# Splitting the zeroing of the count table between GpSimd and VectorE, regrouping the own-row store semaphores, and loading the output bias earlier

A Trainium2 kernel in raw Bass, reviewed for correctness before it was run.

## The reference

~~~python
import numpy as np
import jax
import jax.numpy as jnp
def _softmax(x, axis=-1):
    return jax.nn.softmax(x, axis=axis)
def _gelu(x):
    return jax.nn.gelu(x, approximate=True)
def _silu(x):
    return jax.nn.silu(x)
def _sigmoid(x):
    return jax.nn.sigmoid(x)
def _layernorm(x, axis=-1, eps=1e-05):
    m = jnp.mean(x, axis=axis, keepdims=True)
    v = jnp.var(x, axis=axis, keepdims=True)
    return (x - m) / jnp.sqrt(v + eps)
def _scatter_add(tgt, idx, src, axis=0):
    return tgt.at[idx].add(src)
def _segment_sum(src, seg, n):
    return jax.ops.segment_sum(src, seg, n)
kernel_name = 'mk_gnn_preln_d1_gnn_r8_da53ee'
def setup_inputs(seed: int=0):
    np.random.seed(seed)
    _w = jnp.asarray
    def _rec_inputs():
        import jax
        import jax.numpy as jnp
        _gk = jax.random.key(seed)
        x = -0.000202 + 1 * jax.random.normal(jax.random.fold_in(_gk, 1), (6250, 128), jnp.float32)
        src = jax.random.randint(jax.random.fold_in(_gk, 2), (200000,), 0, 6250, jnp.int32)
        dst = jnp.minimum((6250 * jax.random.uniform(jax.random.fold_in(_gk, 3), (200000,)) ** 2.0).astype(jnp.int32), 49999)
        _o = jnp.argsort(dst, stable=True)
        src = src[_o]
        dst = dst[_o]
        return (x, src, dst)
    x, src, dst = _rec_inputs()
    def _L0_gnn_setup():
        import jax, jax.numpy as jnp
        import numpy as np
        N_NODES = 6250
        N_EDGES = 50000
        IN_DIM = 128
        HIDDEN = 128
        OUT_DIM = 128
        MIX = 4
        def _gelu(x):
            return jax.nn.gelu(x, approximate=False)
        key = jax.random.key(seed)
        ks = jax.random.split(key, 8)
        X = jax.random.normal(ks[0], (N_NODES, IN_DIM), dtype=jnp.float32)
        edge_index = jax.random.randint(ks[1], (2, N_EDGES), 0, N_NODES, dtype=jnp.int64)
        s = lambda fan_in: 1.0 / np.sqrt(fan_in)
        W1 = jax.random.uniform(ks[2], (HIDDEN, IN_DIM), jnp.float32, -s(IN_DIM), s(IN_DIM))
        b1 = jax.random.uniform(ks[3], (HIDDEN,), jnp.float32, -s(IN_DIM), s(IN_DIM))
        WA = jax.random.uniform(ks[4], (HIDDEN, HIDDEN), jnp.float32, -s(HIDDEN), s(HIDDEN))
        WB = jax.random.uniform(ks[5], (MIX, HIDDEN), jnp.float32, -s(HIDDEN), s(HIDDEN))
        W2 = jax.random.uniform(ks[6], (OUT_DIM, 2 * HIDDEN), jnp.float32, -s(2 * HIDDEN), s(2 * HIDDEN))
        b2 = jax.random.uniform(ks[7], (OUT_DIM,), jnp.float32, -s(2 * HIDDEN), s(2 * HIDDEN))
        return {'X': X, 'edge_index': edge_index, 'W1': W1, 'b1': b1, 'WA': WA, 'WB': WB, 'W2': W2, 'b2': b2}
    _L0_gnn_all = _L0_gnn_setup()
    _L0_gnn_in = {k: v for k, v in _L0_gnn_all.items() if k in ('W1', 'b1', 'WA', 'WB', 'W2', 'b2')}
    del _L0_gnn_all
    return {'x': x, 'src': src, 'dst': dst, 'L0_gnn_W1': _L0_gnn_in['W1'], 'L0_gnn_b1': _L0_gnn_in['b1'], 'L0_gnn_WA': _L0_gnn_in['WA'], 'L0_gnn_WB': _L0_gnn_in['WB'], 'L0_gnn_W2': _L0_gnn_in['W2'], 'L0_gnn_b2': _L0_gnn_in['b2']}
def reference(x, src, dst, L0_gnn_W1, L0_gnn_b1, L0_gnn_WA, L0_gnn_WB, L0_gnn_W2, L0_gnn_b2):
    import jax
    import jax.numpy as jnp
    def _L0_gnn_ref(X, edge_index, W1, b1, WA, WB, W2, b2):
        import jax, jax.numpy as jnp
        import numpy as np
        N_NODES = 6250
        N_EDGES = 50000
        IN_DIM = 128
        HIDDEN = 128
        OUT_DIM = 128
        MIX = 4
        def _gelu(x):
            return jax.nn.gelu(x, approximate=False)
        num_nodes = X.shape[0]
        H = _gelu(X @ W1.T + b1)
        src, dst = (edge_index[0], edge_index[1])
        X_src = H[src]
        W_tar = _gelu(X_src @ WA.T) @ WB.T
        cross = X_src[:, :, None] * W_tar[:, None, :]
        agg = jax.ops.segment_sum(cross, dst, num_segments=num_nodes)
        agg = _gelu(agg)
        out_edge = jnp.einsum('ehm,em->eh', agg[dst], W_tar)
        ones = jnp.ones((src.shape[0],), X.dtype)
        cnt = jax.ops.segment_sum(ones, dst, num_segments=num_nodes)
        agg_node = jax.ops.segment_sum(out_edge, dst, num_segments=num_nodes)
        agg_node = agg_node / jnp.maximum(cnt, 1.0)[:, None]
        feat = _gelu(jnp.concatenate([agg_node, H], axis=1))
        out = feat @ W2.T + b2
        return out
    edge_index = jnp.stack([src, dst])
    h = jnp.maximum(_layernorm(x, axis=-1), 0.0)
    x = x + _L0_gnn_ref(h, edge_index, L0_gnn_W1, L0_gnn_b1, L0_gnn_WA, L0_gnn_WB, L0_gnn_W2, L0_gnn_b2)
    return x
_drawn_inputs = setup_inputs
def setup_inputs(seed=0):
    import zlib
    import numpy as np
    out = dict(_drawn_inputs(seed))
    spreads = {}
    factors = {'L0_gnn_b1': 6.811, 'L0_gnn_WA': 8.0, 'L0_gnn_WB': 8.0}
    for name, (base, spread) in spreads.items():
        noise = np.random.default_rng([zlib.crc32(name.encode()), seed]).standard_normal(out[name].shape)
        drawn = base * np.exp(spread * noise) if base else spread * noise
        out[name] = jnp.asarray(drawn.astype(out[name].dtype))
    for name, factor in factors.items():
        out[name] = (out[name] * factor).astype(out[name].dtype)
    return out
~~~

## The kernel before

This version passed the check below.

Parts that the change does not touch are left out, as marked.

~~~python
import concourse.bass as bass
from concourse import mybir
from contextlib import ExitStack
from functools import partial
P = 128
N = 6250
E = 200000
D = 128
MIX = 4
NT = -(-N // P)
NCH = -(-NT // 4)
G = 2
GPS = 7
U = GPS * G
STEPS = -(-E // (P * U))
ET = STEPS * U
NG = ET // G
GP = 112
GC = NG // GP
W = 24
PASSES = -(-N // W)
NACC = N + W
MS = 3
ROW = D + MIX
RS = ROW + 1
PAD_DST = 1 << 20
CG = 4
CT = NT * CG * G
CN = 416
CW = 8
AW = CN + CW
PL = MIX + 1
SPL = 3
WROWS = MIX * SPL
EXACT = 256
AB = 7
NAB = NT // AB
S1 = NT
S2 = PL * NAB
assert CT + (S1 + S2) * U == ET and NAB * AB == NT and AB <= GPS
EPS = 1e-5
RSQRT_BITS = 0x5F3759DF
assert NG == GP * GC and NACC >= NT * P
def gnn_kernel(nc, x, src_e, dst_e, dst_g, w1t, b1, wat, wbt, w2t, b2, out):
    f32 = mybir.dt.float32
    i32 = mybir.dt.int32
    i16 = mybir.dt.int16
    bf16 = mybir.dt.bfloat16
    f16 = mybir.dt.float16
    ALU = mybir.AluOpType
    ACT = mybir.ActivationFunctionType
    AX = mybir.AxisListType
    ctx = ExitStack()
    with ctx:
        def sb(name, shape, dt=f32):
            return ctx.enter_context(nc.sbuf_tensor(name, shape, dt))
        def sem(name):
            return ctx.enter_context(nc.semaphore(name))
        table = nc.dram_tensor("node_table", [NT * P, ROW], f32, kind="Internal").ap()
        parts = nc.dram_tensor("product_parts", [PL, NT, P, SPL * P], bf16, kind="Internal").ap()
        own = nc.dram_tensor("own_part", [P, NT, D], f32, kind="Internal").ap()
        most_d = nc.dram_tensor("largest_counts", [P], f32, kind="Internal").ap()
        sums_d = nc.dram_tensor("mix_sums", [MIX + 1, NT * P], f32, kind="Internal").ap()
        weights_d = nc.dram_tensor("mix_weights", [WROWS, NT * P], bf16, kind="Internal").ap()
        bounds = nc.dram_tensor("window_bounds", [2, NG], i32, kind="Internal").ap()
        counts = sb("counts", [P, NT, AW], bf16)
        x_sb = counts[:, :, :].rearrange("p a n -> p (a n)").bitcast(f32)[:, 0:NT * D]\
            .rearrange("p (a d) -> p a d", d=D)
        words = counts[:, :, :].rearrange("p a n -> p (a n)").bitcast(f32)
        def behind_x(at, size):
            return words[:, NT * D + at:NT * D + at + size]
        ident = behind_x(0, P)
        w1_sb = behind_x(P, D)
        wa_sb = behind_x(P + D, D)
        w2b_sb = behind_x(P + 2 * D, D)
        b2_sb = behind_x(P + 3 * D, D)
        rstd = behind_x(P + 4 * D, NT)
        mv = behind_x(P + 4 * D + NT, 2 * NT).rearrange("p (a s) -> p a s", s=2)
        weights = behind_x(0, NT * P // 2).bitcast(bf16)[0:WROWS, :]
        sums_n = behind_x(NT * P // 2, PL * NT).rearrange("p (m a) -> p m a", m=PL)
        acc = sb("acc", [P, PL, NACC])
        accs = acc[0:PL, MIX, :]
        edges = sb("edges", [P, 2, ET], i32)
        src_i, dst_i = edges[:, 0, :], edges[:, 1, :]
        dloc = dst_i.bitcast(f32)
        gmin = sb("gmin", [GP, GC], i32)
        gmax = sb("gmax", [GP, GC], i32)
        gspan = sb("gspan", [GP, GC], i32)
# ... lines 89 to 140 left out
        ps = ctx.enter_context(nc.psum_tensor("ps", [P, 8, 512], f32))
        XQ = [0, 4, 12, 20, 28, 36, 44, NT]
        XP = len(XQ) - 1
        ld_x = [sem(f"ld_x{i}") for i in range(XP)]
        ld_w = sem("ld_w")
        ld_b2 = sem("ld_b2")
        ld_src = sem("ld_src")
        ld_dst = sem("ld_dst")
        ld_dstg = sem("ld_dstg")
        consts = sem("consts")
        zeroed = sem("zeroed")
        chosen = sem("chosen")
        dve = sem("dve_chain")
# ... lines 154 to 173 left out
        added = sem("added")
        own_stored = [sem(f"own_stored{i}") for i in range(2)]
        own_loaded = [sem(f"own_loaded{i}") for i in range(4)]
        marks_ready = sem("marks_ready")
# ... lines 178 to 278 left out
        def scatter_step(v, tile, group, n, between):
            def masks(j):
                for t in range(G):
                    s = G * j + t
                    v.wait_ge(gathered[s], 16 * n + 16)
                    last = nc.vector.scalar_tensor_tensor(
                        mask[:, j % MS, t, :, :], iota[:, :, :], dloc[:, bass.ds(tile + s, 1)],
                        ring[:, s, D:D + MIX + 1][:, :, None].to_broadcast([P, MIX + 1, W]),
                        ALU.is_equal, ALU.mult)
                last.then_inc(masks_ready, 1)
# ... lines 289 to 309 left out
        def add_counts(v, i, g, starts):
            v.wait_ge(counted, CG * i + g + 1)
            v.wait_ge(counts_added, CG * i + g + 1)
            at = counts[:, :, bass.ds(starts[g], CW)]
            nc.vector.tensor_tensor(at, at, ps[:, 3 + g % 2, 0:NT * CW].rearrange("p (a w) -> p a w", w=CW),
                                    ALU.add).then_inc(counts_added, 1)
# ... lines 316 to 326 left out
                pe.wait_ge(prod_ready, t - 2)
            for b in range(2):
                last = nc.tensor.matmul(ps[:, 2 * (t % 3) + b, 0:P * len(tiles(c))], choose[:, 2 * h + b, :],
                                        weights[:, P * 4 * c:P * 4 * c + P * len(tiles(c))], start=True, stop=True)
            last.then_inc(spread, 1)
        def node_rows(pe, c):
            if c >= 2:
                pe.wait_ge(h_copied, c - 1)
            pe.wait_ge(gu_ready, c + 1)
            for j in range(len(tiles(c))):
                nc.tensor.transpose(ps[:, 4 + c % 2, P * j:P * j + P], ht[c % 3][:, P * j:P * j + P], ident)
            if c > 0:
                pe.wait_ge(t_copied, c)
            for j in range(len(tiles(c))):
                m = MIX * j
                last = nc.tensor.matmul(ps[:, 6, m:m + MIX], gu[c % 2][:, P * j:P * j + P],
                                        wb_sb[:, :], start=True, stop=True)
            last.then_inc(rows_ready, 1)
            if c > 0:
                pe.wait_ge(own_added, c)
            pe.wait_ge(gh_ready, c + 1)
            for j in range(len(tiles(c))):
                last = nc.tensor.matmul(ps[:, 7, P * j:P * j + P], gh[c % 2][:, P * j:P * j + P], w2b_sb,
                                        start=True, stop=True)
            last.then_inc(own_ready, 1)
        def sum_step(pe, n, between):
            for j in range(GPS):
                pe.wait_ge(masks_ready, GPS * n + j + 1)
                o = ps[:, j % MS, :]
                for t in range(G):
                    nc.tensor.matmul(o[:, 0:MIX * W], ring[:, G * j + t, 0:D],
                                     mask[:, j % MS, t, 0:MIX, :], start=(t == 0), stop=(t == G - 1))
                for t in range(G):
                    last = nc.tensor.matmul(o[0:PL, MIX * W:(MIX + 1) * W], ring[:, G * j + t, D:RS],
                                            mask[:, j % MS, t, MIX, :], start=(t == 0), stop=(t == G - 1))
                last.then_inc(group_summed, 1)
                if j in between:
                    between[j]()
        def count(pe, i, g):
            pe.wait_ge(hots_ready, CG * i + g + 1)
            for t in range(G):
                last = nc.tensor.matmul(ps[:, 3 + g % 2, 0:NT * CW], hot_b[:, g % 2, t, :], hot_a[:, g % 2, t, :],
                                        start=(t == 0), stop=(t == G - 1))
            last.then_inc(counted, 1)
        def general_path(eng, step):
            eng.wait_ge(flag_ready, 1)
            flagged = eng.value_load(flag[0:1, 0:1], min_val=0, max_val=1)
            with eng.If(flagged >= 1):
                widest = eng.value_load(span[0:1, 0:1], min_val=0, max_val=N)
                with eng.Fori(0, PASSES) as q:
                    with eng.If(widest >= q * W):
                        with eng.Fori(0, STEPS) as i:
                            step(eng, i, S1 + S2 + q * STEPS + i)
        def table_stored(eng):
            eng.wait_ge(row_stored[0], 16 * ((NCH + 1) // 2))
            eng.wait_ge(row_stored[1], 16 * (NCH // 2))
        def load_parts(sp_, m0, m1):
            with sp_.Fori(m0, m1) as m:
                with sp_.Fori(0, NAB) as ab:
                    sp_.wait_ge(multiplied, NAB * m + ab + 1)
                    sp_.dma_start(cbuf.rearrange("p a s d -> p a (s d)"),
                                  parts[bass.ds(m, 1), bass.ds(AB * ab, AB), :, :]
                                  .rearrange("m a p x -> p (m a) x")).then_inc(cbuf_loaded, 16)
        def store(sp_, c):
            k = len(tiles(c))
            sp_.wait_ge(res_ready, c + 1)
            sp_.dma_start(out[:, 4 * c:4 * c + k, :], res[:, c % 2, 0:k, :]).then_inc(res_stored[c % 2], 16)
        @block.sync
        def _(sp_):
            sp_.dma_start(x_sb[:, XQ[0]:XQ[1], :], x[:, XQ[0]:XQ[1], :]).then_inc(ld_x[0], 16)
            sp_.dma_start(x_sb[:, XQ[1]:XQ[2], :], x[:, XQ[1]:XQ[2], :]).then_inc(ld_x[1], 16)
            for t, a in ((w1_sb, w1t), (wa_sb, wat), (wb_sb[:, :], wbt)):
                sp_.dma_start(t, a).then_inc(ld_w, 16)
            sp_.dma_start(w2a_sb[:, :], w2t[:, 0, :]).then_inc(ld_w, 16)
            sp_.dma_start(w2b_sb, w2t[:, 1, :]).then_inc(ld_w, 16)
            sp_.dma_start(b1_sb[:, :], b1).then_inc(ld_w, 16)
            sp_.dma_start(dstg, dst_g).then_inc(ld_dstg, 16)
            for q in range(2, XP):
                sp_.dma_start(x_sb[:, XQ[q]:XQ[q + 1], :], x[:, XQ[q]:XQ[q + 1], :]).then_inc(ld_x[q], 16)
            sp_.dma_start(dst_i, dst_e).then_inc(ld_dst, 16)
            sp_.dma_start(src_i, src_e).then_inc(ld_src, 16)
            sp_.dma_start(b2_sb, b2.to_broadcast([P, D])).then_inc(ld_b2, 16)
            sp_.wait_ge(bounds_ready, 1)
            sp_.dma_start(bounds[0, :].rearrange("(p c) -> p c", c=GC), gmin[:, :]).then_inc(st_bounds, 16)
            sp_.dma_start(bounds[1, :].rearrange("(p c) -> p c", c=GC), gspan[:, :]).then_inc(st_bounds, 16)
            sp_.wait_ge(st_bounds, 32)
            sp_.dma_start(base_b, bounds[0:1, :].to_broadcast([P, NG])).then_inc(ld_base, 16)
            sp_.dma_start(spans, bounds[1:2, :]).then_inc(ld_base, 16)
            for c in range(NCH):
                k = len(tiles(c))
                sp_.wait_ge(h_copied, c + 1)
                sp_.wait_ge(t_copied, c + 1)
                sp_.dma_start(table[cols(c), :].rearrange("(a p) d -> p a d", p=P),
                              row[:, c % 2, 0:k, :]).then_inc(row_stored[c % 2], 16)
                sp_.wait_ge(own_added, c + 1)
                sp_.dma_start(own[:, 4 * c:4 * c + k, :], x_sb[:, 4 * c:4 * c + k, :])\
                    .then_inc(own_stored[c % 2], 16)
            sp_.sem_inc(parts_free, 1)
            table_stored(sp_)
            sp_.wait_ge(marks_ready, 1)
            sp_.dma_start(crow, table[0:P, :]).then_inc(crow_loaded, 16)
            with sp_.Fori(1, NT) as i:
                sp_.wait_ge(products_made, i)
                sp_.dma_start(crow, table[bass.ds(P * i, P), :]).then_inc(crow_loaded, 16)
                sp_.wait_ge(part_lo, i)
                sp_.dma_start(parts[:, bass.ds(i - 1, 1), :, :].rearrange("m a p x -> p (m a) x"),
                              c3.rearrange("p m s d -> p m (s d)")).then_inc(parts_stored, 16)
                sp_.wait_ge(parts_stored, 16 * i)
                sp_.sem_inc(parts_free, 1)
            sp_.wait_ge(part_lo, NT)
            sp_.dma_start(parts[:, NT - 1, :, :].rearrange("m p x -> p m x"),
                          c3.rearrange("p m s d -> p m (s d)")).then_inc(parts_stored, 16)
            sp_.wait_ge(parts_stored, 16 * NT)
            load_parts(sp_, 0, 1)
            sp_.wait_ge(most_ready, 1)
            sp_.dma_start(most_d.rearrange("(p a) -> p a", a=1), most_p[:, :]).then_inc(most_stored, 16)
            sp_.wait_ge(most_stored, 16)
            sp_.dma_start(most_r, most_d.rearrange("(a p) -> a p", a=1)).then_inc(most_loaded, 16)
            load_parts(sp_, 1, PL)
            sp_.wait_ge(edges_done, 1)
            sp_.wait_ge(multiplied, S2 + 1)
            sp_.dma_start(sums_d, accs[:, 0:NT * P]).then_inc(sums_stored, 16)
            sp_.wait_ge(sums_stored, 16)
            sp_.dma_start(sums_n, sums_d.rearrange("r (p a) -> p r a", a=NT)).then_inc(sums_loaded, 16)
            for q in range(4):
                a = slice(16 * q, min(16 * q + 16, NT))
                sp_.dma_start(x_sb[:, a, :], own[:, a, :]).then_inc(own_loaded[q], 16)
            sp_.wait_ge(weights_ready, 1)
            sp_.dma_start(weights_d.rearrange("r (p a) -> p r a", a=NT),
                          parts_n.rearrange("p m s a -> p (m s) a")).then_inc(weights_stored, 16)
            sp_.wait_ge(weights_stored, 16)
            sp_.dma_start(weights, weights_d).then_inc(weights_loaded, 16)
            for c in range(NCH):
                store(sp_, c)
            sp_.wait_ge(res_stored[0], 16 * ((NCH + 1) // 2))
            sp_.wait_ge(res_stored[1], 16 * (NCH // 2))
        @block.gpsimd
        def _(pool):
            pool.memset(ident, 0.0).then_inc(consts, 1)
            pool.iota(iota[:, :, :], [[0, MIX + 1], [1, W]], base=0, channel_multiplier=0,
                      allow_small_or_imprecise_dtypes=True).then_inc(consts, 1)
            pool.iota(iota_a[:, :], [[1, NT * CW]], base=0, channel_multiplier=0,
                      allow_small_or_imprecise_dtypes=True).then_inc(consts, 1)
            pool.iota(iota_b[:, :], [[1, P]], base=0, channel_multiplier=0,
                      allow_small_or_imprecise_dtypes=True).then_inc(consts, 1)
            pool.wait_ge(consts, 4)
            pool.affine_select(out=ident, in_=ident, compare_op=ALU.not_equal, fill=1.0,
                               base=0, pattern=[[-1, P]], channel_multiplier=1).then_inc(consts, 1)
            pool.memset(ring[:, :, ROW:RS], 1.0).then_inc(consts, 1)
            pool.memset(zero[:, :], 0.0).then_inc(consts, 1)
            clear = [acc[:, m, NACC * q // 3:NACC * (q + 1) // 3] for m in (*range(MIX - 1), MIX) for q in range(3)]
            assert len(clear) == NCH - 1
            for c in range(NCH):
                if c == 0:
                    pool.wait_ge(ld_b2, 16)
                else:
                    pool.memset(clear[c - 1], 0.0).then_inc(zeroed, 1)
                k = len(tiles(c))
                pool.wait_ge(z_ready, c + 1)
                pool.tensor_tensor(x_sb[:, 4 * c:4 * c + k, :], x_sb[:, 4 * c:4 * c + k, :],
                                   b2_sb[:, None, :].to_broadcast([P, k, D]), ALU.add).then_inc(b2_added, 1)
            pool.sem_inc(group_summed, GPS)
            for first in (added, counts_added, rest_made, multiplied, product_added):
                pool.sem_inc(first, 1)
            table_stored(pool)
            with pool.Fori(0, S1 + S2) as i:
                gather_step(pool, i)
            general_path(pool, lambda eng, i, n: gather_step(eng, n))
            pool.wait_ge(counted, S1 * CG)
            pool.memset(choose[:, :, :], 1.0).then_inc(chosen, 1)
            pool.wait_ge(chosen, 1)
            pool.affine_select(out=choose[:, :, :], in_=choose[:, :, :], compare_op=ALU.is_ge, fill=0.0,
                               base=0, pattern=[[-SPL, MIX], [0, P]], channel_multiplier=1).then_inc(chosen, 1)
            pool.wait_ge(chosen, 2)
            pool.affine_select(out=choose[:, :, :], in_=choose[:, :, :], compare_op=ALU.is_ge, fill=0.0,
                               base=SPL - 1, pattern=[[SPL, MIX], [0, P]], channel_multiplier=-1).then_inc(chosen, 1)
            for c in range(NCH):
                pool.wait_ge(prod_ready, 2 * c + 2)
                pool.tensor_tensor(acc[:, 0:2, cols(c)], acc[:, 0:2, cols(c)], acc[:, 2:4, cols(c)],
                                   ALU.add).then_inc(pair_ready, 1)
        @block.scalar
        def _(act):
            def normalise(c):
                act.wait_ge(stats_ready, x_part(c) + 1)
                if c >= 2:
                    act.wait_ge(zt_ready, c - 1)
                for j, a in enumerate(tiles(c)):
                    last = nc.scalar.activation(z[c % 2][:, j, :], x_sb[:, a, :], ACT.Identity,
                                                scale=rstd[:, a:a + 1], bias=mv[:, a, 0:1])
                last.then_inc(z_ready, 1)
            normalise(0)
            act.wait_ge(ld_w, 96)
            for c in range(NCH + 3):
                if c + 1 < NCH:
                    normalise(c + 1)
                if c < NCH:
                    k = P * len(tiles(c))
                    act.wait_ge(zt_ready, c + 1)
                    if c >= 2:
                        act.wait_ge(h_ready, c - 1)
                    nc.scalar.activation(hn[c % 2][:, 0:k], ps[:, c % 2, 0:k], ACT.Relu).then_inc(hn_ready, 1)
                if 1 <= c < NCH + 1:
                    b = c - 1
                    k = P * len(tiles(b))
                    act.wait_ge(h_ready, b + 1)
                    if b >= 3:
                        act.wait_ge(rows_ready, b - 2)
                    nc.scalar.activation(ht[b % 3][:, 0:k], ps[:, 2, 0:k], ACT.Gelu, bias=b1_sb[:, :])\
                        .then_inc(ht_ready, 1)
                if 2 <= c < NCH + 2:
                    b = c - 2
                    k = P * len(tiles(b))
                    act.wait_ge(u_ready, b + 1)
                    if b >= 2:
                        act.wait_ge(own_ready, b - 1)
                    nc.scalar.activation(gu[b % 2][:, 0:k], ps[:, 3, 0:k], ACT.Gelu).then_inc(gu_ready, 1)
                    nc.scalar.activation(gh[b % 2][:, 0:k], ht[b % 3][:, 0:k], ACT.Gelu).then_inc(gh_ready, 1)
                if c >= 3:
                    h_rows(act, c - 3)
            act.wait_ge(ld_src, 16)
            act.wait_ge(marks_ready, 1)
            nc.scalar.activation(cf[:, MIX, :], iota_b[:, :], ACT.Copy, scale=0.0).then_inc(plane_set, 1)
            act.wait_ge(plane_set, 1)
            nc.scalar.activation(cf[:, MIX, MIX:PL], ring[:, 0, ROW:RS], ACT.Copy).then_inc(plane_set, 1)
            act.wait_ge(plane_set, 2)
            def split_step(i):
                for j in range(GPS):
                    index_copy(act, CT + U * i, i, j)
                    if j == 0:
                        act.wait_ge(crow_loaded, 16 * i)
                        act.wait_ge(rest_made, i)
                        for m in range(MIX):
                            nc.scalar.activation(cf[:, m, :], crow[:, 0:D], ACT.Copy, scale=crow[:, D + m:D + m + 1])
                        nc.scalar.activation(cf[:, MIX, 0:MIX], crow[:, D:ROW], ACT.Copy).then_inc(products_made, 1)
                    if j == 1:
                        act.wait_ge(products_made, i)
                        act.wait_ge(parts_free, i)
                        nc.scalar.activation(c3[:, :, 0, :], cf, ACT.Copy).then_inc(part_hi, 1)
# ... lines 565 to 579 left out
            act.wait_ge(edges_done, 1)
            for c in range(NCH + 2):
                if c < NCH:
                    nc.scalar.activation(acc[:, 0:MIX, cols(c)], acc[:, 0:MIX, cols(c)], ACT.Gelu).then_inc(ga_ready, 1)
                if c >= 2:
                    node_gelu(act, c - 2)
        @block.vector
        def _(v):
            link_count = [0]
            def link(ins):
                ins.then_inc(dve, 1)
                link_count[0] += 1
            def chained():
                v.wait_ge(dve, link_count[0])
            def statistics(a0, a1, part):
                v.wait_ge(ld_x[part], 16)
                for a in range(a0, a1):
                    link(nc.vector.bn_stats(stats[:, a, :], x_sb[:, a, :]))
                chained()
                for a in range(a0, a1):
                    link(nc.vector.bn_aggr(mv[:, a, :], stats[:, a, :]))
                chained()
                var, r = mv[:, a0:a1, 1], rstd[:, a0:a1]
                link(nc.vector.tensor_scalar_add(var, var, EPS))
                chained()
                link(nc.vector.tensor_scalar(r.bitcast(i32), var.bitcast(i32), 1, None, ALU.logical_shift_right))
                chained()
                link(nc.vector.tensor_scalar(r.bitcast(i32), r.bitcast(i32), -1.0, float(RSQRT_BITS),
                                             ALU.mult, ALU.add))
                for _ in range(3):
                    chained()
                    link(nc.vector.tensor_tensor(newton[:, a0:a1], r, r, ALU.mult))
                    chained()
                    link(nc.vector.scalar_tensor_tensor(newton[:, a0:a1], newton[:, a0:a1], -0.5, var,
                                                        ALU.mult, ALU.mult))
                    chained()
                    link(nc.vector.scalar_tensor_tensor(r, newton[:, a0:a1], 1.5, r, ALU.add, ALU.mult))
                chained()
                mean = mv[:, a0:a1, 0]
                nc.vector.scalar_tensor_tensor(mean, mean, -1.0, r, ALU.mult, ALU.mult).then_inc(stats_ready, 1)
            for q in (0, 1):
                statistics(XQ[q], XQ[q + 1], q)
            for c in range(NCH + 3):
                if c % 2 == 0 and c // 2 + 2 < XP:
                    q = c // 2 + 2
                    statistics(XQ[q], XQ[q + 1], q)
                if c == 1:
                    v.wait_ge(ld_dstg, 16)
                    nc.vector.tensor_reduce(gmin[:, :], dstg, axis=AX.X, op=ALU.min)
                    link(nc.vector.tensor_reduce(gmax[:, :], dstg, axis=AX.X, op=ALU.max))
                    chained()
                    nc.vector.tensor_tensor(gspan[:, :], gmax[:, :], gmin[:, :], ALU.subtract)\
                        .then_inc(bounds_ready, 1)
                if c >= 3:
                    table_rows(v, c - 3)
            v.wait_ge(ld_base, 32)
            v.wait_ge(ld_dst, 16)
            v.wait_ge(ld_src, 16)
            link(nc.vector.tensor_tensor(dloc.rearrange("p (g t) -> p g t", t=G),
                                         dst_i.rearrange("p (g t) -> p g t", t=G),
                                         base_b[:, :, None].to_broadcast([P, NG, G]), ALU.subtract))
            link(nc.vector.tensor_reduce(span[:, :], spans, axis=AX.X, op=ALU.max))
            link(nc.vector.tensor_reduce(marks[:, 0:1], spans, axis=AX.X, op=ALU.max))
            link(nc.vector.tensor_reduce(marks[:, 1:2], spans[:, 0:S1 * CG], axis=AX.X, op=ALU.max))
            link(nc.vector.tensor_tensor(tops, base_b[0:1, 0:S1 * CG], spans[:, 0:S1 * CG], ALU.add))
            link(nc.vector.tensor_scalar(key_a[:, :].bitcast(i32), src_i[:, 0:CT], P.bit_length() - 1, None,
                                         ALU.logical_shift_right))
            chained()
            link(nc.vector.tensor_reduce(marks[:, 2:3], tops, axis=AX.X, op=ALU.max))
            chained()
            link(nc.vector.tensor_copy(base, base_b[0:1, :]))
            nc.vector.tensor_scalar_min(base_c, base_b[0:1, 0:S1 * CG], float(CN)).then_inc(marks_ready, 1)
            link(nc.vector.scalar_tensor_tensor(key_b[:, :], key_a[:, :].bitcast(i32), -float(P), src_i[:, 0:CT],
                                                ALU.mult, ALU.add))
            link(nc.vector.scalar_tensor_tensor(key_a[:, :], key_a[:, :].bitcast(i32), float(CW), dloc[:, 0:CT],
                                                ALU.mult, ALU.add))
            link(nc.vector.memset(acc[:, MIX - 1, :], 0.0))
            v.wait_ge(own_stored[0], 16 * ((NCH + 1) // 2))
            v.wait_ge(own_stored[1], 16 * (NCH // 2))
            link(nc.vector.memset(counts[:, :, :], 0.0))
            v.wait_ge(zeroed, NCH - 1)
            v.wait_ge(marks_ready, 1)
            chained()
            with v.Fori(0, S1) as i:
                starts = window_starts(v, start_regs_c, base_c, CG * i, CN)
                def leave_rest():
                    v.wait_ge(part_hi, i + 1)
                    nc.vector.tensor_tensor(rest, cf, c3[:, :, 0, :], ALU.subtract).then_inc(rest_made, 1)
                def last_part():
                    v.wait_ge(part_mid, i + 1)
                    v.wait_ge(rest_made, i + 2)
                    nc.vector.tensor_tensor(c3[:, :, 2, :], rest, c3[:, :, 1, :], ALU.subtract).then_inc(part_lo, 1)
                scatter_step(v, CT + U * i, S1 * CG + GPS * i, i, {
                    0: lambda: hots(v, i, 0),
                    1: lambda: hots(v, i, 1),
                    2: lambda: (add_counts(v, i, 0, starts), hots(v, i, 2)),
                    4: lambda: (leave_rest(), add_counts(v, i, 1, starts), hots(v, i, 3)),
                    5: lambda: add_counts(v, i, 2, starts),
                    6: lambda: add_counts(v, i, 3, starts),
                })
                last_part()
            def product_steps(m0, m1):
                with v.Fori(m0, m1) as m:
                    with v.Fori(0, NAB) as ab:
                        u = NAB * m + ab
                        n = S1 + u
                        if m1 == 1:
                            nc.vector.tensor_reduce(most[:, bass.ds(ab, 1)], counts[:, bass.ds(AB * ab, AB), 0:CN],
                                                    axis=AX.XY, op=ALU.max).then_inc(most_made, 1)
                        scatter_step(v, CT + U * n, S1 * CG + GPS * n, n, {})
                        v.wait_ge(multiplied, u + 2)
                        v.wait_ge(added, GPS * (n + 1) + 1)
                        at = acc[:, bass.ds(m, 1), 0:CN].rearrange("p m n -> p (m n)")
                        nc.vector.tensor_tensor(at, at, ps[:, 5, 0:CN], ALU.add).then_inc(product_added, 1)
                        v.wait_ge(product_added, u + 2)
                        v.nop(nofuse=True)
            v.wait_ge(counts_added, S1 * CG + 1)
            product_steps(0, 1)
            v.wait_ge(most_made, NAB)
            nc.vector.tensor_reduce(most_p[:, :], most[:, :], axis=AX.X, op=ALU.max).then_inc(most_ready, 1)
            product_steps(1, PL)
            v.wait_ge(most_loaded, 16)
            link(nc.vector.tensor_reduce(marks[:, 3:4], most_r, axis=AX.X, op=ALU.max))
            chained()
            for q, least in enumerate((W, CW, CN, EXACT)):
                link(nc.vector.tensor_scalar(marks[:, q:q + 1], marks[:, q:q + 1], float(least), None, ALU.is_ge))
            chained()
            nc.vector.tensor_reduce(flag[:, :], marks[:, :], axis=AX.X, op=ALU.max).then_inc(flag_ready, 1)
            v.wait_ge(flag_ready, 1)
            flagged = v.value_load(flag[0:1, 0:1], min_val=0, max_val=1)
            with v.If(flagged >= 1):
                nc.vector.memset(acc[:, 0:MIX, :], 0.0).then_inc(cleared, 1)
                nc.vector.memset(accs, 0.0).then_inc(cleared, 1)
                v.wait_ge(cleared, 2)
                widest = v.value_load(span[0:1, 0:1], min_val=0, max_val=N)
                with v.Fori(0, PASSES) as q:
                    with v.If(widest >= q * W):
                        with v.Fori(0, STEPS) as i:
                            scatter_step(v, U * i, GPS * i, S1 + S2 + q * STEPS + i, {})
                        nc.vector.tensor_scalar(base, base, float(W), float(N), ALU.add, ALU.min).then_inc(moved, 1)
                        nc.vector.tensor_scalar_add(iota[:, :, :], iota[:, :, :], float(W)).then_inc(moved, 1)
                        v.wait_ge(moved, 2 * q + 2)
                        v.nop(nofuse=True)
            nc.vector.memset(done[:, :], 0.0).then_inc(edges_done, 1)
            v.wait_ge(sums_loaded, 16)
            count = sums_n[:, MIX, :]
            link(nc.vector.tensor_scalar_max(count, count, 1.0))
            chained()
            link(nc.vector.reciprocal(count, count))
            chained()
            link(nc.vector.tensor_tensor(weights_n, sums_n[:, 0:MIX, :],
                                         count[:, None, :].to_broadcast([P, MIX, NT]), ALU.mult))
            chained()
            link(nc.vector.tensor_copy(parts_n[:, :, 0, :], weights_n))
            chained()
            link(nc.vector.tensor_tensor(left_n, weights_n, parts_n[:, :, 0, :], ALU.subtract))
            chained()
            link(nc.vector.tensor_copy(parts_n[:, :, 1, :], left_n))
            chained()
            nc.vector.tensor_tensor(parts_n[:, :, 2, :], left_n, parts_n[:, :, 1, :], ALU.subtract)\
                .then_inc(weights_ready, 1)
            for c in range(NCH + 3):
                if c < NCH:
                    k = P * len(tiles(c))
                    v.wait_ge(ga_ready, c + 1)
                    for h in range(2):
# ... lines 746 to 748 left out
                        nc.vector.tensor_tensor(at, at, ps[:, 2 * (t % 3):2 * (t % 3) + 2, 0:k], ALU.mult)\
                            .then_inc(prod_ready, 1)
                if 1 <= c < NCH + 1:
                    v.wait_ge(pair_ready, c)
                    nc.vector.tensor_tensor(acc[:, 0, cols(c - 1)], acc[:, 0, cols(c - 1)], acc[:, 1, cols(c - 1)],
# ... lines 754 to 757 left out
        def _(pe):
            pe.wait_ge(consts, 7)
            pe.wait_ge(ld_w, 96)
            for c in range(NCH + 3):
                if c < NCH:
                    pe.wait_ge(z_ready, c + 1)
                    if c >= 2:
# ... lines 765 to 767 left out
                    last.then_inc(zt_ready, 1)
                if 1 <= c < NCH + 1:
                    b = c - 1
                    k = P * len(tiles(b))
# ... lines 772 to 774 left out
                    nc.tensor.matmul(ps[:, 2, 0:k], w1_sb, hn[b % 2][:, 0:k], start=True, stop=True)\
                        .then_inc(h_ready, 1)
                if 2 <= c < NCH + 2:
                    b = c - 2
                    k = P * len(tiles(b))
# ... lines 780 to 792 left out
            with pe.Fori(0, PL) as m:
                with pe.Fori(0, NAB) as ab:
                    u = NAB * m + ab
                    def multiply(a):
# ... lines 797 to 799 left out
                        for part in range(SPL):
                            last = nc.tensor.matmul(
                                ps[:, 5, 0:CN], cbuf[:, a, part, :],
                                counts[:, bass.ds(AB * ab + a, 1), 0:CN].rearrange("p a n -> p (a n)"),
                                start=(a == 0 and part == 0), stop=(a == AB - 1 and part == SPL - 1))
                        if a == AB - 1:
# ... lines 806 to 810 left out
            pe.wait_ge(edges_done, 1)
            for c in range(NCH + 2):
                if c < NCH:
                    spread_weights(pe, c, 0)
                    spread_weights(pe, c, 1)
                if c >= 2:
                    project(pe, c - 2)
_OUT = "out_dram"
def kernel(x, src, dst, L0_gnn_W1, L0_gnn_b1, L0_gnn_WA, L0_gnn_WB, L0_gnn_W2, L0_gnn_b2):
# ... lines 820 to 828 left out
    laid_out = {
# ... lines 830 to 837 left out
        "W2t": w2.T.reshape(2, D, D).swapaxes(0, 1),
        "b2": _np.asarray(L0_gnn_b2).reshape(1, D),
    }
    nc = _bacc.Bacc("TRN2", target_bir_lowering=False, num_devices=1)
    arrays, args = {}, []
    for name, a in laid_out.items():
        arrays[f"in_{name}"] = a = _np.ascontiguousarray(a)
        args.append(nc.dram_tensor(f"in_{name}", a.shape, _mybir.dt.from_np(a.dtype), kind="ExternalInput").ap())
    out = nc.dram_tensor(_OUT, (P, NT, D), _mybir.dt.float32, kind="ExternalOutput").ap()
# ... lines 847 to 850 left out
~~~

## The change

The count table shares its SBUF bytes with `x_sb`, so it can be cleared only after the own rows have been stored to DRAM. VectorE used to clear all of it after the last store, on the critical path into the edge phase. The change lets GpSimd, idle at that point, clear the rows of the first ten chunks once their stores have landed, while VectorE clears only the remainder. The bias load moves forward in the sync queue so that GpSimd's in-place bias additions, and the stores behind them, can start sooner.

~~~diff
--- before.py
+++ after.py
@@ -8,8 +8,9 @@
 D = 128
 MIX = 4
 NT = -(-N // P)
 NCH = -(-NT // 4)
+EARLY = 10
 G = 2
 GPS = 7
 U = GPS * G
 STEPS = -(-E // (P * U))
@@ -399,14 +400,14 @@
                 sp_.dma_start(t, a).then_inc(ld_w, 16)
             sp_.dma_start(w2a_sb[:, :], w2t[:, 0, :]).then_inc(ld_w, 16)
             sp_.dma_start(w2b_sb, w2t[:, 1, :]).then_inc(ld_w, 16)
             sp_.dma_start(b1_sb[:, :], b1).then_inc(ld_w, 16)
+            sp_.dma_start(b2_sb, b2.to_broadcast([P, D])).then_inc(ld_b2, 16)
             sp_.dma_start(dstg, dst_g).then_inc(ld_dstg, 16)
             for q in range(2, XP):
                 sp_.dma_start(x_sb[:, XQ[q]:XQ[q + 1], :], x[:, XQ[q]:XQ[q + 1], :]).then_inc(ld_x[q], 16)
             sp_.dma_start(dst_i, dst_e).then_inc(ld_dst, 16)
             sp_.dma_start(src_i, src_e).then_inc(ld_src, 16)
-            sp_.dma_start(b2_sb, b2.to_broadcast([P, D])).then_inc(ld_b2, 16)
             sp_.wait_ge(bounds_ready, 1)
             sp_.dma_start(bounds[0, :].rearrange("(p c) -> p c", c=GC), gmin[:, :]).then_inc(st_bounds, 16)
             sp_.dma_start(bounds[1, :].rearrange("(p c) -> p c", c=GC), gspan[:, :]).then_inc(st_bounds, 16)
             sp_.wait_ge(st_bounds, 32)
@@ -419,9 +420,9 @@
                 sp_.dma_start(table[cols(c), :].rearrange("(a p) d -> p a d", p=P),
                               row[:, c % 2, 0:k, :]).then_inc(row_stored[c % 2], 16)
                 sp_.wait_ge(own_added, c + 1)
                 sp_.dma_start(own[:, 4 * c:4 * c + k, :], x_sb[:, 4 * c:4 * c + k, :])\
-                    .then_inc(own_stored[c % 2], 16)
+                    .then_inc(own_stored[c >= EARLY], 16)
             sp_.sem_inc(parts_free, 1)
             table_stored(sp_)
             sp_.wait_ge(marks_ready, 1)
             sp_.dma_start(crow, table[0:P, :]).then_inc(crow_loaded, 16)
@@ -484,8 +485,10 @@
                 k = len(tiles(c))
                 pool.wait_ge(z_ready, c + 1)
                 pool.tensor_tensor(x_sb[:, 4 * c:4 * c + k, :], x_sb[:, 4 * c:4 * c + k, :],
                                    b2_sb[:, None, :].to_broadcast([P, k, D]), ALU.add).then_inc(b2_added, 1)
+            pool.wait_ge(own_stored[0], 16 * EARLY)
+            pool.memset(words[:, 0:4 * EARLY * D], 0.0).then_inc(zeroed, 1)
             pool.sem_inc(group_summed, GPS)
             for first in (added, counts_added, rest_made, multiplied, product_added):
                 pool.sem_inc(first, 1)
             table_stored(pool)
@@ -653,12 +656,11 @@
                                                 ALU.mult, ALU.add))
             link(nc.vector.scalar_tensor_tensor(key_a[:, :], key_a[:, :].bitcast(i32), float(CW), dloc[:, 0:CT],
                                                 ALU.mult, ALU.add))
             link(nc.vector.memset(acc[:, MIX - 1, :], 0.0))
-            v.wait_ge(own_stored[0], 16 * ((NCH + 1) // 2))
-            v.wait_ge(own_stored[1], 16 * (NCH // 2))
-            link(nc.vector.memset(counts[:, :, :], 0.0))
-            v.wait_ge(zeroed, NCH - 1)
+            v.wait_ge(own_stored[1], 16 * (NCH - EARLY))
+            link(nc.vector.memset(words[:, 4 * EARLY * D:], 0.0))
+            v.wait_ge(zeroed, NCH)
             v.wait_ge(marks_ready, 1)
             chained()
             with v.Fori(0, S1) as i:
                 starts = window_starts(v, start_regs_c, base_c, CG * i, CN)
~~~

## The check

The check is the build for the chip, then a run in the instruction-level simulator with its race detector on. The run must end, and the outputs must be finite and agree with the reference within bounds. The ways it can end:

A. it passes
B. a data race: two accesses to the same memory (SBUF, PSUM or DRAM) that nothing orders, a PSUM bank conflict among them
C. a semaphore race: a wait that different increments can meet, or an increment or clear that is not ordered with a wait and can change what the wait sees
D. deadlock or hang: instructions wait on each other for ever, whether the build finds the cycle, the simulator stops, or the run times out
E. NaN or inf turns up in an output or on the way
F. wrong values: finite, but they differ from the reference by more than the check allows
G. a read of memory that was never written or still holds another tile's data, or an access out of bounds
H. the build refuses the kernel: no space, an operand or instruction that the hardware rules do not allow, or a check of the builder such as low-precision accumulation
I. the chip stops the program with an error

## The review, before the run

**Extents.** `counts` is 49 × 424 bf16, which is 10388 fp32 words per partition. `x_sb` takes words 0 to 6271, and the `behind_x` constants start at 6272. GpSimd clears `words[:, 0:4 * EARLY * D]`, words 0 to 5119, exactly tiles 0 to 39 of chunks 0 to 9. VectorE clears 5120 to 10387: tiles 40 to 48, `ident`, the weights, `b2_sb`, `rstd`, `mv` and the unused tail. The halves are disjoint and cover the table. An fp32 zero is two bf16 zeros.

**Store semaphores.** `own_stored[c >= EARLY]` puts chunks 0 to 9 on index 0 (10 × 16 = 160) and chunks 10 to 12 on index 1 (3 × 16 = 48). The waits are `16 * EARLY` = 160 and `16 * (NCH - EARLY)` = 48. Several DMAs in flight share each semaphore. The Trainium skill page "DMA: Bandwidth & Descriptors" warns that a partial count there does not say which transfer landed. Both waits ask for the full total, so neither can be met early.

**GpSimd memset against earlier users of `x_sb`.**
- The loads and VectorE's statistics precede `stats_ready`, ScalarE's reads precede `z_ready`, and GpSimd waits for that before its bias addition.
- VectorE's in-place addition precedes `own_added`, which sync awaits before each store. `own_stored[0]` at 160 therefore closes every read and write of tiles 0 to 39.
- The load of tiles 36 to 43 crosses word 5120 but finished long before.

**VectorE memset.** It no longer waits for the early stores directly, and it no longer touches their bytes. Index 1 contains chunk 12, the last one. Its `own_added` lies behind the last projection, the last bias addition and the last normalisation. The reads of `ident`, `w2b_sb`, `b2_sb`, `rstd` and `mv` are therefore over.

**`zeroed`.** `clear` has 12 pieces (asserted as `NCH - 1`), each adding 1. The new memset makes 13, and `v.wait_ge(zeroed, NCH)` asks for 13. All increments come from GpSimd, and nothing else can fill the count. `chained()` covers VectorE's own half before the first `add_counts`. TensorE's later reads of `counts` follow VectorE's additions, so GpSimd's writes are ordered before them too.

**DRAM `own`.** The late reload into `x_sb` has no direct wait on the stores. Early stores reach it through GpSimd, `zeroed`, VectorE and `edges_done`; late ones through VectorE's direct wait and `edges_done`.

**Deadlock.** GpSimd now blocks before `pool.sem_inc(group_summed, GPS)` and the other priming increments. The blocked-on stores need table rows, projections and bias additions for chunks 0 to 9. GpSimd has already finished all 13 bias additions by then. The visible node-phase waits use none of the primed semaphores, which previously also came after the chunk loop. GpSimd would next wait in `table_stored(pool)` anyway, so no cycle forms.

**Priming order.** The gathers still follow the priming increments, and PE and VectorE scatter steps depend on those gathers. `counts_added` also has an explicit wait for its first unit. No consumer's increment can overtake its prime through this change.

**Bias load.** `ld_b2` is still one DMA awaited at 16. `ld_w` still has six DMAs for its 96. Visible users of `src_i` and `dst_i` have their own waits, so none needs the bias load to come last.

**Legality and numerics.** GpSimd touches SBUF only, and fp32 memsets on views of this buffer already exist (`ident`). A GpSimd memset may contend with VectorE for the shared port, as the Trainium skill page "SBUF — State Buffer" describes; that costs time, not correctness. No arithmetic changes.

**Least trusted place.** The removal of VectorE's direct wait on the early stores deserves most care, because the path traced above from those stores to the `own` reload now runs through `zeroed`. A hidden `own_stored` wait using the old parity would also break, but `x_sb` is not double-buffered in that phase, so such a wait has no evident purpose.

Chances: A 0.92, B 0.03, C 0.01, D 0.015, E 0.003, F 0.01, G 0.004, H 0.007, I 0.001.

Forecast: A.

## The result

The version passed the check.

## An earlier try

An earlier version of this change failed with a semaphore race:

~~~text
SemaphoreRace: SP (I-129) increments semaphore 151:own_stored0 from 80 to 96 and is not ordered after Pool (I-328)'s wait for it >= 80, which can be met by SP (I-119) (incremented it to 80) and also by this update: on hardware the wait may pass after either.
~~~

From that version to this one:

~~~diff
--- before.py
+++ after.py
@@ -415,19 +415,19 @@
             sp_.dma_start(spans, bounds[1:2, :]).then_inc(ld_base, 16)
             for c in range(NCH):
                 k = len(tiles(c))
                 sp_.wait_ge(h_copied, c + 1)
                 sp_.wait_ge(t_copied, c + 1)
                 sp_.dma_start(table[cols(c), :].rearrange("(a p) d -> p a d", p=P),
                               row[:, c % 2, 0:k, :]).then_inc(row_stored[c % 2], 16)
                 sp_.wait_ge(own_added, c + 1)
                 sp_.dma_start(own[:, 4 * c:4 * c + k, :], x_sb[:, 4 * c:4 * c + k, :])\
-                    .then_inc(own_stored[c % 2], 16)
+                    .then_inc(own_stored[c >= EARLY], 16)
             sp_.sem_inc(parts_free, 1)
             table_stored(sp_)
             sp_.wait_ge(marks_ready, 1)
             sp_.dma_start(crow, table[0:P, :]).then_inc(crow_loaded, 16)
             with sp_.Fori(1, NT) as i:
                 sp_.wait_ge(products_made, i)
                 sp_.dma_start(crow, table[bass.ds(P * i, P), :]).then_inc(crow_loaded, 16)
                 sp_.wait_ge(part_lo, i)
                 sp_.dma_start(parts[:, bass.ds(i - 1, 1), :, :].rearrange("m a p x -> p (m a) x"),
@@ -480,20 +480,19 @@
             for c in range(NCH):
                 if c == 0:
                     pool.wait_ge(ld_b2, 16)
                 else:
                     pool.memset(clear[c - 1], 0.0).then_inc(zeroed, 1)
                 k = len(tiles(c))
                 pool.wait_ge(z_ready, c + 1)
                 pool.tensor_tensor(x_sb[:, 4 * c:4 * c + k, :], x_sb[:, 4 * c:4 * c + k, :],
                                    b2_sb[:, None, :].to_broadcast([P, k, D]), ALU.add).then_inc(b2_added, 1)
-            pool.wait_ge(own_stored[0], 16 * (EARLY // 2))
-            pool.wait_ge(own_stored[1], 16 * (EARLY // 2))
+            pool.wait_ge(own_stored[0], 16 * EARLY)
             pool.memset(words[:, 0:4 * EARLY * D], 0.0).then_inc(zeroed, 1)
             pool.sem_inc(group_summed, GPS)
             for first in (added, counts_added, rest_made, multiplied, product_added):
                 pool.sem_inc(first, 1)
             table_stored(pool)
             with pool.Fori(0, S1 + S2) as i:
                 gather_step(pool, i)
             general_path(pool, lambda eng, i, n: gather_step(eng, n))
             pool.wait_ge(counted, S1 * CG)
@@ -652,20 +651,19 @@
             link(nc.vector.tensor_reduce(marks[:, 2:3], tops, axis=AX.X, op=ALU.max))
             chained()
             link(nc.vector.tensor_copy(base, base_b[0:1, :]))
             nc.vector.tensor_scalar_min(base_c, base_b[0:1, 0:S1 * CG], float(CN)).then_inc(marks_ready, 1)
             link(nc.vector.scalar_tensor_tensor(key_b[:, :], key_a[:, :].bitcast(i32), -float(P), src_i[:, 0:CT],
                                                 ALU.mult, ALU.add))
             link(nc.vector.scalar_tensor_tensor(key_a[:, :], key_a[:, :].bitcast(i32), float(CW), dloc[:, 0:CT],
                                                 ALU.mult, ALU.add))
             link(nc.vector.memset(acc[:, MIX - 1, :], 0.0))
-            v.wait_ge(own_stored[0], 16 * ((NCH + 1) // 2))
-            v.wait_ge(own_stored[1], 16 * (NCH // 2))
+            v.wait_ge(own_stored[1], 16 * (NCH - EARLY))
             link(nc.vector.memset(words[:, 4 * EARLY * D:], 0.0))
             v.wait_ge(zeroed, NCH)
             v.wait_ge(marks_ready, 1)
             chained()
             with v.Fori(0, S1) as i:
                 starts = window_starts(v, start_regs_c, base_c, CG * i, CN)
                 def leave_rest():
                     v.wait_ge(part_hi, i + 1)
                     nc.vector.tensor_tensor(rest, cf, c3[:, :, 0, :], ALU.subtract).then_inc(rest_made, 1)
~~~

## Which parts matter

Each of these was run through the same check:

- the change without its part at lines 403 to 403 (from `sp_.dma_start(dstg, dst_g).then_inc(ld_dstg, 16)`) of the kernel before: deadlocked ("DeadlockException: Deadlock detected! / simulate(): machine quiescent with 17 timeline(s) still parked — deadlock: /   core 0 I-1381: parked on SemWait { wait: SyncWait { sync_type: semaphore, id: 118, ant_name: Some("b2_added"), wait_mode: sem_ge_imm, wait_value: Some(1), wait_reg: None }, receive_overhead_ns: 7 }")
- the change without its part at lines 488 to 488 (from `pool.sem_inc(group_summed, GPS)`) of the kernel before: deadlocked ("DeadlockException: Deadlock detected! / simulate(): machine quiescent with 21 timeline(s) still parked — deadlock: /   core 0 I-1599: parked on SemWait { wait: SyncWait { sync_type: semaphore, id: 113, ant_name: Some("zeroed"), wait_mode: sem_ge_imm, wait_value: Some(13), wait_reg: None }, receive_overhead_ns: 11 }")
- the change without its part at lines 657 to 660 (from `v.wait_ge(own_stored[0], 16 * ((NCH + 1) // 2))`) of the kernel before: deadlocked ("DeadlockException: Deadlock detected! / simulate(): machine quiescent with 22 timeline(s) still parked — deadlock: /   core 0 I-1599: parked on SemWait { wait: SyncWait { sync_type: semaphore, id: 152, ant_name: Some("own_stored1"), wait_mode: sem_ge_imm, wait_value: Some(96), wait_reg: None }, receive_overhead_ns: 7 }")

## Why

The version passes because every printed wait on a changed semaphore asks for the whole of what that semaphore will ever receive, and because the two clears touch disjoint bytes.

**Store semaphores.** `NCH` is 13. Sync now counts with `.then_inc(own_stored[c >= EARLY], 16)`, so index 0 gets chunks 0 to 9, 160 in all, and index 1 gets chunks 10 to 12, 48 in all. GpSimd waits with `pool.wait_ge(own_stored[0], 16 * EARLY)`, which is 160. VectorE waits with `v.wait_ge(own_stored[1], 16 * (NCH - EARLY))`, which is 48.

The earlier try decides this point. It kept `own_stored[c % 2]`, and GpSimd waited for `16 * (EARLY // 2)`, 80, on each index. Index 0 reaches 80 at its fifth even chunk, chunk 8, and goes on to 96 with chunk 10. The tool reported that the wait for 80 "can be met by SP (I-119)" and also by the update from 80 to 96. Increments from chunk 10 could stand in for those of an early store that had not finished. The memset could then zero `x_sb` words while that store was still reading them. Index 1 had the same shape with chunk 11, but the message names index 0 only.

**VectorE's wait must follow the regrouping.** In code order, sync's chunk loop makes the increments and then ends, and VectorE's waits stand just before its memset. With the old VectorE lines left in place, the first wait, for 112 on index 0, is covered by 160. The second asks for 96 on index 1, where the loop gives only 48. The run parked on `own_stored1` with wait value 96.

**The thirteenth `zeroed`.** GpSimd's chunk loop gives 12 increments, and the new memset after the loop gives the thirteenth. VectorE's `v.wait_ge(zeroed, NCH)` follows its own memset. Without GpSimd's wait and memset, the run parked on `zeroed` at 13. That wait also orders GpSimd's half of the table before VectorE's first `add_counts`.

**Extents.** `words[:, 0:4 * EARLY * D]` is words 0 to 5119, tiles 0 to 39, which is chunks 0 to 9. VectorE's `words[:, 4 * EARLY * D:]` starts at tile 40. One chunk more on GpSimd's side would have zeroed chunk 10 without waiting for its store (not run).

**Constants behind `x_sb`.** VectorE's half covers `ident`, `w1_sb`, `wa_sb`, `w2b_sb`, `b2_sb`, `rstd` and `mv`. Index 1 includes chunk 12, whose store sync issues only after `sp_.wait_ge(own_added, c + 1)`. The increment of `own_added` is not printed, but the passing run's race detector found no use of these values left unordered with the memset.

**Reload of `own`.** Sync reloads `x_sb` after `sp_.wait_ge(edges_done, 1)`. The early stores reach that point through GpSimd's wait, `zeroed` and VectorE; the late ones through VectorE's own wait.

**Bias load.** In code order, GpSimd's `pool.wait_ge(ld_b2, 16)` stands before the first addition that increments `b2_added`. Without the inserted load, no load of `b2_sb` is left at all, because the old one is still deleted. `ld_b2` stays at 0, and the run parked on `b2_added` at 1.

**What stays open.** The bias run shows that the load must exist, not that its earlier place matters. No run kept GpSimd's memset and dropped only its wait on `own_stored[0]`. Whether the inputs took the flagged general path is not shown, nor is any time saved.

## On a chip

No chip run is shown, and neither is any gain in time. The skill page "SBUF — State Buffer" says that GpSimd and VectorE share an SBUF port pair with an exclusive lock, but that a VectorE instruction with at most one SBUF input, outside the two-port modes, does not contend for it. VectorE's memset has no SBUF input, so on that account the two memsets do not block each other. A VectorE instruction in a two-port mode could contend with GpSimd's memset; that costs time and leaves the values alone.

## The review in hindsight

The forecast was right. The step that decided it was "Both waits ask for the full total, so neither can be met early", after counting 160 and 48. That is exactly the property the earlier try lacked, and the count of 13 for `zeroed` agrees with the run that parked without the thirteenth increment.

The remark that "A hidden `own_stored` wait using the old parity would also break" is borne out by the run that kept VectorE's old waits, which parked at 96 on index 1.

The least trusted place was given as the transitive path through `zeroed`; the passing run reported no race on the `own` reload, which does not show that this path is what orders it. The known failure next door lay in how stores in flight are grouped on a semaphore, a point the review had already examined and closed by counting.

## What to carry to other kernels

When a wait for all transfers becomes a wait for the first few, check whether later transfers in flight increment the same semaphore. If they do, a partial count can be met by the wrong transfer, so give the early group its own semaphore and wait for its full total. After regrouping increments or adding a producer, recompute every wait on those semaphores: here an old wait for 96 met a total of 48, and a wait for 13 starved at 12.
